# A change to a kernel

A Trainium2 kernel in raw Bass. Each change is traced through the code before it is run; then its result is given, and at the end why.

## The inputs

The reference program's inputs, by name, type and shape:

~~~text
x: float32 [6250, 256]
src: int32 [200000]
dst: int32 [200000]
edge_weight: float32 [200000]
L0_gnn_W: float32 [256, 256]
L0_mix_Wq: float32 [256, 256]
L0_mix_Wkv: float32 [512, 256]
L0_mix_Wproj: float32 [256, 256]
L0_mix_bproj: float32 [256]
L0_ffn_W_fx: float32 [256, 512]
L0_ffn_b_fx: float32 [512]
L0_ffn_W_x: float32 [256, 512]
L0_ffn_b_x: float32 [512]
L0_ffn_W_slice: float32 [64, 64]
L0_ffn_b_slice: float32 [64]
L0_ffn_W_q: float32 [64, 64]
L0_ffn_W_k: float32 [64, 64]
L0_ffn_W_v: float32 [64, 64]
L0_ffn_W_out: float32 [512, 256]
L0_ffn_b_out: float32 [256]
L0_ffn_temperature: float32 [1, 8, 1, 1]
L1_gnn_c1_w1: float32 [256, 256]
L1_gnn_c1_b1: float32 [256]
L1_gnn_c1_w2: float32 [256, 256]
L1_gnn_c1_b2: float32 [256]
L1_gnn_c1_g: float32 [256]
L1_gnn_c1_b: float32 [256]
L1_gnn_bn1_g: float32 [256]
L1_gnn_bn1_b: float32 [256]
L1_gnn_c2_w1: float32 [256, 256]
L1_gnn_c2_b1: float32 [256]
L1_gnn_c2_w2: float32 [256, 256]
L1_gnn_c2_b2: float32 [256]
L1_gnn_c2_g: float32 [256]
L1_gnn_c2_b: float32 [256]
L1_gnn_bn2_g: float32 [256]
L1_gnn_bn2_b: float32 [256]
L1_mix_wq: float32 [256, 256]
L1_mix_wk: float32 [256, 256]
L1_mix_wv: float32 [256, 256]
L1_mix_wo: float32 [256, 256]
L1_mix_bo: float32 [256]
L1_mix_ln_k_g: float32 [64]
L1_mix_ln_k_b: float32 [64]
L1_mix_ln_v_g: float32 [64]
L1_mix_ln_v_b: float32 [64]
L1_ffn_gamma: float32 [256]
L1_ffn_beta: float32 [256]
L1_ffn_Wr: float32 [256, 8]
L1_ffn_br: float32 [8]
L1_ffn_W1: float32 [8, 256, 512]
L1_ffn_b1: float32 [8, 512]
L1_ffn_W2: float32 [8, 512, 256]
L1_ffn_b2: float32 [8, 256]
~~~

## The kernel

This version passes the check below. Parts that the changes do not touch are left out, as marked.

~~~python
import concourse.bass as bass
from concourse import mybir
from contextlib import ExitStack, contextmanager
F32 = mybir.dt.float32
I32 = mybir.dt.int32
I16 = mybir.dt.int16
BF16 = mybir.dt.bfloat16
ALU = mybir.AluOpType
ACT = mybir.ActivationFunctionType
AX = mybir.AxisListType
P = 128
NODES = 6250
EDGES = 200000
C = 256
KC = C // P
TILES = -(-NODES // P)
LAST = NODES - (TILES - 1) * P
PADDED = TILES * P
SUB = 8
TRIPS = -(-EDGES // (P * SUB * 4))
GROUPS = 4 * TRIPS
WINDOW = 64
MARGIN = 32
HYBRID_TRIPS = 25
SUPERS = HYBRID_TRIPS + 1
VISITS = 4 * HYBRID_TRIPS
CHUNKS = 4 * SUPERS
DUOS = 15
DUO_CODES = 2 * TILES
DUO_COLS = CHUNKS * DUOS
DUO_ROUND = 120
# ... lines 32 to 37 left out
VIRTUAL = 4 * SLOTS
FIRST_DENSE = NODES - SUPERS * VIRTUAL
# ... lines 40 to 46 left out
SLOT_TILES = (2 * PADDED + EXPERTS * (P - 1)) // P
# ... lines 48 to 64 left out
def pipelined(engine, head, tail, ahead=1, middle=None, late=None):
    def heads(t, u, i):
# ... lines 67 to 145 left out
def stage(nc):
    sems = []
    with ExitStack() as ctx:
        def sem(name):
            sems.append(ctx.enter_context(nc.semaphore(name)))
            return sems[-1]
        sb = lambda name, shape, dt=F32: ctx.enter_context(nc.sbuf_tensor(name, shape, dt))
        pb = lambda name, shape=(P, 512), dt=F32: ctx.enter_context(nc.psum_tensor(name, list(shape), dt))
# ... lines 154 to 159 left out
def at(buf, t):
    if isinstance(t, int):
        return buf[:, t, :]
    return buf[:, bass.ds(t, 1), :].rearrange("p a n -> p (a n)")
def nodes(k, t, tiles=1):
    return k.sums_t[:, :, t * P:(t + tiles) * P] if isinstance(t, int) else k.sums_t[:, :, bass.ds(t * P, tiles * P)]
def setup_stage(nc, k):
# ... lines 167 to 194 stand in the diff
        near = sb("near", [P, NEAR])
        within = sb("within", [P, NEAR])
        covered = sb("covered", [P, COLS])
        src_high = sb("src_high", [P, COLS])
        src_low = sb("src_low", [P, COLS])
        spans = sb("spans", [P, VISITS + 2 * GROUPS])
        least = sb("least", [P, 5])
# ... lines 202 to 215 stand in the diff
        by_chunk = lambda ap: ap.rearrange("p (g k) -> p g k", k=SUB)
        pieces = [(0, VISITS)] + [(VISITS + b * GROUPS + f, min(P, GROUPS - f)) for b in range(2) for f in (0, P)]
        batches = [(f, b) for b in range(0, R, 4) for f in range(3)]
# ... lines 219 to 232 stand in the diff
                sp.dma_start(k.late_dram[1], src_low[:, :]).then_inc(s_stored, 16)
                sp.wait_ge(s_duo_copied, len(batches))
                sp.dma_start(k.duo_dram[0], code_t[:, :]).then_inc(s_stored, 16)
                sp.dma_start(k.duo_dram[1], low_t[:, :]).then_inc(s_stored, 16)
                sp.dma_start(k.duo_weight, weight_t[:, :]).then_inc(s_stored, 16)
                sp.wait_ge(s_x, 16)
                sp.wait_ge(s_stored, 96)
            @block.gpsimd
# ... lines 241 to 256 stand in the diff
                               allow_small_or_imprecise_dtypes=True).then_inc(s_iota, 1)
                nc.gpsimd.memset(k.half[:, :], -0.5).then_inc(s_half, 1)
                nc.gpsimd.iota(k.window_id[:, :], pattern=[[1, WINDOW]], base=0, channel_multiplier=0,
                               allow_small_or_imprecise_dtypes=True)
                nc.gpsimd.iota(k.low_id[:, :, :], pattern=[[1, P], [0, DUOS]], base=0, channel_multiplier=0,
# ... lines 262 to 301 stand in the diff
                nc.vector.tensor_scalar(part[:, 1, :], src[:, :], 7, None, ALU.arith_shift_right).then_inc(s_src_part, 1)
                dve.wait_ge(s_node, 1)
                nc.vector.tensor_scalar(near[:, :], node[:, 0:NEAR], float(FIRST_DENSE), FAR, ALU.is_ge, ALU.mult).then_inc(s_node, 1)
                dve.wait_ge(s_src_part, 2)
                nc.vector.tensor_copy(src_low[:, :], part[:, 0, :]).then_inc(s_src_part, 1)
# ... lines 307 to 312 stand in the diff
                nc.vector.tensor_scalar(part[:, 0, :], dst[:, :], 1, None, ALU.arith_shift_right).then_inc(s_src_part, 1)
                dve.wait_ge(s_node, 3)
                nc.vector.tensor_reduce(spans[:, 0:VISITS], by_chunk(near[:, :]), AX.X, ALU.min).then_inc(s_spans, 1)
                dve.wait_ge(s_src_part, 5)
                nc.vector.tensor_copy(pair, part[:, 0, :]).then_inc(s_node, 1)
                nc.vector.memset(covered[:, 0:1], 1.0).then_inc(s_node, 1)
                dve.wait_ge(s_node, 5)
                nc.vector.tensor_tensor(covered[:, 1:COLS], pair[:, 1:COLS], pair[:, 0:COLS - 1], ALU.is_gt).then_inc(s_node, 1)
                dve.wait_ge(s_turned, 1)
                nc.vector.tensor_reduce(least[0:VISITS, 0:1], turned[0:VISITS, 0:P], AX.X, ALU.min).then_inc(s_v, 1)
                dve.wait_ge(s_v, 1)
                nc.vector.tensor_scalar(over[0:VISITS, 0, :], least[0:VISITS, 0:1].to_broadcast([VISITS, P]), float(PADDED), None, ALU.min).then_inc(s_over, 1)
                dve.wait_ge(s_node, 6)
                nc.vector.scalar_tensor_tensor(covered[:, :], node[:, :], float(FIRST_DENSE), covered[:, :], ALU.is_ge, ALU.mult).then_inc(s_node, 1)
                dve.wait_ge(s_node, 7)
                nc.vector.scalar_tensor_tensor(covered[:, :], node[:, :], float(NODES), covered[:, :], ALU.is_ge, ALU.max).then_inc(s_node, 1)
                dve.wait_ge(s_wide, 1)
                nc.vector.tensor_scalar(k.bounds[0:1, 0:VISITS], wide_ps[0:1, 0:VISITS], float(MARGIN), None, ALU.add)
                nc.vector.tensor_tensor(by_chunk(within[:, :]), by_chunk(near[:, :]), wide_ps[:, 0:VISITS].unsqueeze(2).to_broadcast([P, VISITS, SUB]), ALU.subtract).then_inc(s_left, 1)
                dve.wait_ge(s_left, 1)
                dve.wait_ge(s_node, 8)
                nc.vector.scalar_tensor_tensor(covered[:, 0:NEAR], within[:, :], float(WINDOW), covered[:, 0:NEAR], ALU.is_lt, ALU.max).then_inc(s_node, 1)
                dve.wait_ge(s_node, 9)
                left = pair
                for b, (far, op) in enumerate(((FAR, ALU.min), (-FAR, ALU.max))):
                    first = VISITS + b * GROUPS
                    nc.vector.scalar_tensor_tensor(left[:, :], covered[:, :], far, node[:, :], ALU.mult, ALU.add).then_inc(s_node, 1)
                    dve.wait_ge(s_node, 10 + 2 * b)
# ... lines 341 to 347 stand in the diff
                duo_within = duo_dst.bitcast(F32)
                dve.wait_ge(s_iota, 3)
                nc.vector.tensor_scalar(duo_i[:, :, :], duo_src, 7, None, ALU.arith_shift_right).then_inc(s_duo, 1)
                nc.vector.tensor_copy(duo_within, duo_dst).then_inc(s_duo, 1)
                dve.wait_ge(s_duo, 1)
                nc.vector.tensor_scalar(duo_src, duo_src, P - 1, None, ALU.bitwise_and).then_inc(s_duo, 1)
# ... lines 354 to 356 left out
                nc.vector.tensor_tensor(duo_within, duo_within, duo_node[:, :].unsqueeze(2).to_broadcast([DUO_ROUND, R, P]), ALU.subtract).then_inc(s_duo, 1)
                dve.wait_ge(s_duo, 5)
                nc.vector.scalar_tensor_tensor(duo_high, duo_within, float(TILES), duo_high, ALU.mult, ALU.add).then_inc(s_duo, 1)
                nc.vector.tensor_scalar(duo_inside, duo_within, 2.0, None, ALU.is_lt).then_inc(s_duo, 1)
                dve.wait_ge(s_duo, 7)
                nc.vector.scalar_tensor_tensor(duo_high, duo_high, float(NO_CODE - CENTRE), duo_inside, ALU.add, ALU.mult).then_inc(s_duo, 1)
                dve.wait_ge(s_duo, 8)
                nc.vector.tensor_scalar(duo_high, duo_high, float(-NO_CODE), None, ALU.add).then_inc(s_codes, 1)
                dve.wait_ge(s_turned, 2)
                for n, (first, size) in enumerate(pieces[1:]):
                    nc.vector.tensor_reduce(least[0:size, n + 1:n + 2], turned[0:size, n * P:(n + 1) * P], AX.X, ALU.min if n < 2 else ALU.max).then_inc(s_v, 1)
                dve.wait_ge(s_v, 5)
                for n, (first, size) in enumerate(pieces[1:]):
                    limit = (float(PADDED), ALU.min) if n < 2 else (-1.0, ALU.max)
                    nc.vector.tensor_scalar(over[0:size, n + 1, :], least[0:size, n + 1:n + 2].to_broadcast([size, P]), limit[0], None, limit[1]).then_inc(s_over, 1)
                dve.wait_ge(s_wide, 2)
                lowest = wide_ps[:, 0:GROUPS]
                nc.vector.tensor_scalar(k.bounds[0:1, VISITS:VISITS + GROUPS], lowest[0:1, :], float(MARGIN), None, ALU.add).then_inc(s_v, 1)
                nc.vector.tensor_scalar(k.bounds[0:1, VISITS + GROUPS:VISITS + 2 * GROUPS], wide_ps[0:1, GROUPS:2 * GROUPS], float(MARGIN + 1), None, ALU.add).then_inc(s_v, 1)
                nc.vector.tensor_tensor(by_chunk(node[:, :]), by_chunk(node[:, :]), lowest.unsqueeze(2).to_broadcast([P, GROUPS, SUB]), ALU.subtract).then_inc(s_node, 1)
                nc.vector.tensor_scalar(src_high[:, :], src_high[:, :], float(-CENTRE), None, ALU.add).then_inc(s_node, 1)
                dve.wait_ge(s_node, 15)
                nc.vector.scalar_tensor_tensor(node[:, :], node[:, :], float(TILES), src_high[:, :], ALU.mult, ALU.add).then_inc(s_node, 1)
# ... lines 380 to 401 left out
                step(nc.vector.tensor_scalar(k.late_next[:, n + 1:n + 2], row[:, 2, 0:1], 0.0, float(n), ALU.mult, ALU.add))
                dve.wait_ge(s_r, 2)
                nc.vector.tensor_tensor(k.norm[:, :], root[:, :], linked[:, :], ALU.mult).then_inc(s_r, 1)
            @block.scalar
            def _(act):
                for n, (f, first) in enumerate(batches):
                    act.wait_ge(s_duo_turned, n + 1)
                    cols = slice(first * DUO_ROUND, min(first + 4, R) * DUO_ROUND)
                    out = (code_t, low_t, weight_t)[f]
# ... lines 411 to 436 stand in the diff
                    return nc.tensor.transpose(wide_ps[:, at:at + size], over[0:size, n, :], k.ident[0:size, 0:size])
                pe.wait_ge(s_spans, 1)
                nc.tensor.transpose(turned[0:VISITS, 0:P], spans[:, 0:VISITS], k.ident[:, :]).then_inc(s_turned, 1)
# ... lines 440 to 443 left out
                for n, (first, size) in enumerate(pieces[1:]):
                    last = nc.tensor.transpose(turned[0:size, n * P:(n + 1) * P], spans[:, first:first + size], k.ident[:, :])
                last.then_inc(s_turned, 1)
                pe.wait_ge(s_codes, 2)
                for n, (f, first) in enumerate(batches):
                    if n >= 4:
                        pe.wait_ge(s_duo_copied, n - 3)
                    rounds = range(first, min(first + 4, R))
# ... lines 452 to 462 left out
class Gather:
    def __init__(self, nc, k, name, weighted, turn, sb, pb, sem):
# ... lines 465 to 472 left out
        self.s_free = [sem(f"{name}_slots_free{j}") for j in range(2)]
        self.s_turn, self.s_equal, self.s_hot, self.s_total, self.s_by_node, self.s_turned, self.s_added = (sem(f"{name}_{n}") for n in (
            "gather_turn", "equal_ready", "hot_ready", "total_ready", "total_copied", "total_turned", "total_added"))
    def load_edges(self, sp, i, b):
        k = self.k
        for j in range(2):
            sp.wait_ge(self.s_free[j], 2 * i + b + 1)
        half = 2 * i + b
        edges = k.ins["edges"][half] if isinstance(half, int) else k.ins["edges"][bass.ds(half, 1), :, :, :].rearrange("a p f m -> (a p) f m")
        sp.dma_start(self.edge[b][:, :, :], edges).then_inc(self.s_edge[b], 16)
        sp.dma_start(self.within[b][:, :], k.within_dram[:, steps_of(half, 16)]).then_inc(self.s_edge[b], 16)
    def gather(self, pool):
        nc, k = self.nc, self.k
        with pool.Fori(0, HYBRID_TRIPS) as i:
            for b in range(2):
                pool.wait_ge(self.s_edge[b], 32 * i + 32)
                for j in range(2):
                    pool.wait_ge(self.s_free[j], 2 * i + b + 2)
                    pool.sem_inc(self.s_turn, 1)
                    for m in range(SUB):
                        nc.gpsimd.indirect_dma_start(
                            out=self.rows[:, j, m, :], out_offset=None, in_=k.table,
                            in_offset=bass.IndirectOffsetOnAxis(ap=self.edge[b][:, 0, SUB * j + m:SUB * j + m + 1], axis=0),
                        ).then_inc(k.s_rows[j], 16)
    def make_hot(self, dve, i, n):
        nc, b, j = self.nc, n // 2, n % 2
        mine = slice(SUB * j, SUB * (j + 1))
# ... lines 500 to 507 left out
        if self.weighted:
            equal.then_inc(self.s_equal, 1)
            dve.wait_ge(self.s_equal, 4 * i + n + 1)
            weight = self.edge[b][:, 2, mine].bitcast(F32).unsqueeze(2).to_broadcast(shape)
# ... lines 512 to 547 left out
class Dense:
# ... lines 549 to 559 left out
        self.uses, self.before = ((0, 1, 0, 1), (-2, -1, 0, 1)) if weighted else ((0, 1, 2, 0), (-1, -3, -2, 0))
# ... lines 561 to 563 left out
        self.low_hot = [by_sub() for u in range(1 if weighted else 3)]
        self.code = sb(f"{name}_code", [P, 4 * DUOS], BF16)
        self.low = sb(f"{name}_low", [P, 4 * DUOS], BF16)
        self.weight = sb(f"{name}_weight", [P, 4 * DUOS]) if weighted else None
# ... lines 568 to 574 left out
        self.s_part = [sem(f"{name}_part_loaded{q}") for q in range(4)]
        self.s_meta, self.s_low, self.s_piece, self.s_hot, self.s_bank, self.s_block, self.s_out, self.s_by_slot, self.s_turned = (sem(f"{name}_{n}") for n in (
            "codes_loaded", "low_ready", "pieces_ready", "dense_hot", "bank_built", "block_copied", "dense_out", "by_slot_copied", "by_slot_turned"))
    FIRST_BANK = 9
    def load_codes(self, sp, s):
        k = self.k
        sp.wait_ge(self.s_hot, 4 * s + 1)
        mine = steps_of(s, 4 * DUOS)
# ... lines 583 to 586 left out
    def save_block(self, sp, s):
        sp.wait_ge(self.s_block, 12 * s + 15)
        block = self.block.rearrange("p t v -> p (t v)")
        blocks = self.k.blocks_dram
        kept = blocks[s] if isinstance(s, int) else blocks[bass.ds(s, 1), :, :].rearrange("a p n -> (a p) n")
        sp.dma_start(kept, block).then_inc(self.s_saved, 16)
    def load_part(self, sp, s, q):
        first, last = self.CUTS[q] * VIRTUAL, self.CUTS[q + 1] * VIRTUAL
        blocks = self.k.blocks_dram
# ... lines 596 to 613 left out
    def make_hot(self, dve, s, c):
# ... lines 615 to 622 left out
        low_hot = self.low_hot[0 if self.weighted else u]
        mine = slice(c * DUOS, (c + 1) * DUOS)
# ... lines 625 to 627 left out
        last = nc.vector.tensor_tensor(self.code_hot[u], self.k.code_id[:, 0:DUO_CODES].unsqueeze(1).to_broadcast(wide), self.code[:, mine].unsqueeze(2).to_broadcast(wide),
                                       ALU.is_equal)
# ... lines 630 to 668 left out
        first, last = self.CUTS[q], self.CUTS[q + 1]
# ... lines 670 to 688 left out
class Late:
# ... lines 690 to 697 left out
        self.left, self.low, self.weight = (cut(n) for f in range(3))
        self.block = cut(TILES * SLOT_W).rearrange("p (t v) -> p t v", v=SLOT_W)
        self.code_hot = cut(CODES * SUB).rearrange("p (j c) -> p j c", j=SUB)
        self.low_hot = cut(P * SUB).rearrange("p (c j) -> p c j", j=SUB)
        self.by_slot = cut(C)[0:SLOT_W]
        self.code = cut(SUB)
        self.s_load, self.s_v, self.s_p = (sem(f"{name}_late_{n}") for n in ("loaded", "vector", "tensor"))
# ... lines 705 to 732 left out
    def vector(self, dve, added):
        nc, k, d = self.nc, self.k, self.d
        def body(w, c, values):
            v, p, a = values
            mine = bass.ds(c * SUB, SUB)
# ... lines 738 to 779 left out
def hybrid_stage(nc, k, name, weighted, turn, sb, pb, sem, work, blocks=None):
# ... lines 781 to 783 left out
    PAIRS = TILES // 2
# ... lines 785 to 795 left out
    def of_tile(tiles, n, do, *args):
# ... lines 797 to 946 left out
def residents(nc, k, ctx):
    sb = lambda name, shape, dt=F32: ctx.enter_context(nc.sbuf_tensor(name, shape, dt))
    k.carried = ctx.enter_context(nc.semaphore("carried_waits"))
    k.s_rows = [ctx.enter_context(nc.semaphore(f"rows_gathered{j}")) for j in range(2)]
# ... lines 951 to 957 left out
    k.ident = sb("ident", [P, P])
    k.ones = sb("ones", [P, P])
    k.half = sb("half", [P, 1])
    k.zero_b = sb("zero_b", [P, P], BF16)
# ... lines 962 to 970 left out
    k.bn_shift = sb("bn_shift", [P, KC])
    k.gather_from = sb("gather_from", [P, SLOT_TILES], I32)
    k.add_to = sb("add_to", [P, SLOT_TILES], I32)
    k.slot = sb("slot", [P, TILES, 2], I32)
    k.expert_of = sb("expert_of", [P, SLOT_TILES], I32)
    k.s_taken = [ctx.enter_context(nc.semaphore(f"expert_rows_gathered{b}")) for b in range(ROW_BUFFERS)]
    k.s_record = ctx.enter_context(nc.semaphore("records_gathered"))
    k.s_sum = ctx.enter_context(nc.semaphore("expert_rows_added"))
    k.s_weights = ctx.enter_context(nc.semaphore("expert_weights_loaded"))
    k.mix1 = k.mix0
    k.s_back = [ctx.enter_context(nc.semaphore(f"rows_back{r}")) for r in range(TILES // BACK)]
def wide_residents(nc, k, ctx):
    k.wide = wide = ctx.enter_context(nc.sbuf_tensor("wide", [P, TILES * 2 * C + KC * (MARGIN + WINDOW)], F32))
    n = KC * (MARGIN + PADDED + WINDOW)
# ... lines 985 to 1004 left out
def row_scale(nc, pool, k, s_step, s_rstd):
    pool.wait_ge(s_step, MOMENTS)
    nc.gpsimd.tensor_tensor(k.rstd[:, :], k.moment[:, 0, :], k.half[:, 0:1].to_broadcast([P, TILES]), ALU.pow).then_inc(s_rstd, 1)
# ... lines 1008 to 1022 left out
def keys_stage(nc, k):
    with stage(nc) as (sb, pb, sem):
# ... lines 1025 to 1032 left out
        blocks = sb("ky_blocks", [P, P])
        ctx_t = sb("ky_ctx_t", [P, KC, P])
        turned = [pb(f"ky_turned{u}") for u in range(2)]
# ... lines 1036 to 1045 left out
        with nc.Block() as block:
# ... lines 1047 to 1105 left out
            def _(pe):
# ... lines 1107 to 1123 left out
                def products(t, u, rows):
# ... lines 1125 to 1128 left out
                    for a in range(KC):
                        half = slice(a * P, (a + 1) * P)
                        last = nc.tensor.matmul(context[:, half], val[u][0:rows, half], key[u][0:rows, half], start=False, stop=stop,
                                                skip_group_check=True)
# ... lines 1133 to 1157 left out
        self.turned, self.query = first[:, 0:C], first[:, C:2 * C]
# ... lines 1159 to 1184 left out
        sp.dma_start(self.x[u][:, :], tile_rows(self.k.ins["x_in"], t)).then_inc(self.s_x_in[u], 16)
# ... lines 1186 to 1259 left out
def first_update_stage(nc, k):
    PART = 7
    with stage(nc) as (sb, pb, sem):
# ... lines 1263 to 1267 left out
        s_agg, s_out, s_x, s_stats, s_step, s_rstd = (
# ... lines 1269 to 1317 left out
def slice_weights_stage(nc, k):
    with stage(nc) as (sb, pb, sem):
# ... lines 1320 to 1331 left out
        with nc.Block() as block:
# ... lines 1333 to 1359 left out
            def _(pe):
                pe.wait_ge(s_w, 80)
                pe.wait_ge(s_wide, 1)
                for q in range(4):
                    cols = slice(q * P, (q + 1) * P)
# ... lines 1365 to 1368 left out
def slices_stage(nc, k, token, logits):
    with stage(nc) as (sb, pb, sem):
# ... lines 1371 to 1378 left out
        turned = [pb(f"sw_turned{u}") for u in range(2)]
# ... lines 1380 to 1468 left out
def slice_attention(nc, k, token, ps):
    with stage(nc) as (sb, pb, sem):
# ... lines 1471 to 1493 left out
        V, T = 20, 8
        with nc.Block() as block:
# ... lines 1496 to 1554 left out
            def _(pe):
                pe.wait_ge(s_w, 80)
                for q in range(4):
                    base = 2 + V * q
# ... lines 1559 to 1581 left out
def second_update_stage(nc, k):
    with stage(nc) as (sb, pb, sem):
# ... lines 1584 to 1586 left out
        turned = [pb(f"su_turned{u}") for u in range(2)]
        out = [pb(f"su_out{u}") for u in range(2)]
        s_w, s_kept = (sem(f"su_{n}") for n in ("bias_loaded", "x_stored"))
        s_soft, s_turned, s_copied, s_out, s_add, s_x, s_stats, s_step, s_rstd = (sem(f"su_{n}") for n in (
# ... lines 1591 to 1658 left out
        self.turned = self.kv_ps[:, 0:C]
# ... lines 1660 to 1752 left out
        turned = [pb(f"ta_turned{u}") for u in range(2)]
# ... lines 1754 to 1818 left out
def attention_matrix(nc, k, keys, banks):
# ... lines 1820 to 1828 left out
    with stage(nc) as (sb, pb, sem):
# ... lines 1830 to 1841 left out
        half = by_half(cut(KC * C))
        s_w, s_v, s_p, s_col, s_diag, s_sums = (sem(f"am_{n}") for n in ("weights_loaded", "vector_steps", "tensor_steps", "key_sums_copied", "key_sums_spread", "key_sums_ready"))
        with nc.Block() as block:
# ... lines 1845 to 1853 left out
            def _(dve):
# ... lines 1855 to 1860 left out
                for a in range(KC):
                    part = slice(a * P, (a + 1) * P)
# ... lines 1863 to 1925 left out
def convolve_stage(nc, k, name, w2_in, b2_in, gamma1, beta1, gamma2, beta2, scale, shift, last=False):
    CHUNK = 448
    CHUNKS = PADDED // CHUNK
    SHORT = NODES - (CHUNKS - 1) * CHUNK
    chunk = lambda c: k.sums_t[:, :, c * CHUNK:(c + 1) * CHUNK] if isinstance(c, int) else k.sums_t[:, :, bass.ds(c * CHUNK, CHUNK)]
    with stage(nc) as (sb, pb, sem):
# ... lines 1932 to 1982 left out
        with nc.Block() as block:
            @block.scalar
            def _(act):
                for c in range(CHUNKS):
                    for a in range(KC):
                        part = chunk(c)[:, a, :]
# ... lines 1989 to 2055 left out
        self.turned, self.out = bank[:, 0:C], spare[:, 0:C]
# ... lines 2057 to 2060 left out
        self.s_turned, self.s_t, self.s_out, self.s_x, self.s_bias = (sem(f"as_{n}") for n in (
            "row_turned", "turned_copied", "out_ready", "out_added", "bias_added"))
# ... lines 2063 to 2116 left out
def third_update_stage(nc, k, scale, shift):
    with stage(nc) as (sb, pb, sem):
        h_t = [sb(f"tu_h_t{u}", [P, KC, P]) for u in range(2)]
        res = [sb(f"tu_res{u}", [P, C]) for u in range(2)]
        turned = [pb(f"tu_turned{u}") for u in range(2)]
# ... lines 2122 to 2165 left out
def router_stage(nc, k):
    E = EXPERTS
# ... lines 2168 to 2171 left out
    with stage(nc) as (sb, pb, sem):
# ... lines 2173 to 2180 left out
        turned = [pb(f"ro_turned{u}") for u in range(2)]
# ... lines 2182 to 2184 left out
        s_x, s_z, s_zg, s_xn, s_turned, s_xt, s_lg, s_logit = (sem(f"ro_{n}") for n in (
# ... lines 2186 to 2248 left out
def place_rows(nc, k, logit, cut):
    E = EXPERTS
    wide3 = [P, TILES, E]
    with stage(nc) as (sb, pb, sem):
# ... lines 2253 to 2256 left out
        before = sb("pl_before", [P, P])
        full = sb("pl_full", [P, E])
        full_i = sb("pl_full_i", [P, 2, E], I32)
        base = sb("pl_base", [P, 2, E])
# ... lines 2261 to 2266 left out
        with nc.Block() as block:
# ... lines 2268 to 2274 left out
            def _(dve):
# ... lines 2276 to 2299 left out
                tile_sums = in_tile[:, 0:TILES * E].rearrange("p (t e) -> p t e", e=E)
# ... lines 2301 to 2334 left out
            def _(pool):
# ... lines 2336 to 2339 left out
                nc.gpsimd.affine_select(out=before[:, :], in_=before[:, :], compare_op=ALU.is_ge, fill=1.0, base=0,
                                        pattern=[[-1, P]], channel_multiplier=1).then_inc(s_c, 1)
# ... lines 2342 to 2365 left out
def invert_stage(nc, k):
    ROUND = 7
    PAIRS = 2 * ROUND
    ROUNDS = TILES // ROUND
    T = SLOT_TILES
# ... lines 2371 to 2375 left out
    with stage(nc) as (sb, pb, sem):
# ... lines 2377 to 2381 left out
        low = [cut(P * PAIRS // 2).bitcast(BF16).rearrange("p (m s) -> p m s", m=PAIRS) for u in range(2)]
        lane = cut(2)
        tiles = cut(TILES).bitcast(BF16)[:, 0:2 * TILES]
        part = cut(4 * TILES).bitcast(I32).rearrange("p (f n) -> p f n", f=2)
# ... lines 2386 to 2389 left out
        sums, turned = pb("iv_sums"), pb("iv_turned")
        s_const, s_part, s_split, s_hot, s_low, s_ready, s_used, s_sum, s_copied, s_turned, s_step = (sem(f"iv_{n}") for n in (
            "constants", "slots_split", "parts_rounded", "hot_ready", "low_ready", "round_ready", "round_multiplied", "sums_ready", "sums_copied", "sums_turned", "index_steps"))
        slots = k.slot[:, :, :].rearrange("p t r -> p (t r)")
        with nc.Block() as block:
# ... lines 2395 to 2403 left out
            def _(dve):
# ... lines 2405 to 2410 left out
                for r in range(ROUNDS):
                    u = r % 2
                    mine = slice(r * PAIRS, (r + 1) * PAIRS)
# ... lines 2414 to 2462 left out
def multiply_stage(nc, k):
# ... lines 2464 to 2468 left out
    B = ROW_BUFFERS
    with stage(nc) as (sb, pb, sem):
# ... lines 2471 to 2477 left out
        turned = [pb(f"ex_turned{u}") for u in range(2)]
# ... lines 2479 to 2486 left out
        with nc.Block() as block:
# ... lines 2488 to 2494 left out
            def _(pool):
                def gather(t):
                    nc.gpsimd.indirect_dma_start(out=rows[t % B], out_offset=None, in_=k.expert_rows,
                                                 in_offset=bass.IndirectOffsetOnAxis(ap=k.gather_from[:, t:t + 1], axis=0)).then_inc(k.s_taken[t % B], 16)
# ... lines 2499 to 2509 left out
            def _(act):
                start_at_two(act, s_rows_t, s_hid)
                def copy_turned(t, b):
# ... lines 2513 to 2515 left out
                    nc.scalar.activation(rows_t[u].rearrange("p a n -> p (a n)"), turned[u][:, 0:C], ACT.Copy).then_inc(s_rows_t, 1)
# ... lines 2517 to 2523 left out
            def _(dve):
# ... lines 2525 to 2527 left out
                def add_bias(t, b):
# ... lines 2529 to 2533 left out
                    nc.vector.tensor_tensor(pre[u], up[u][:, :], b1[:, bass.ds(e, 1), :].rearrange("p a n -> p (a n)"), ALU.add).then_inc(s_pre, 1)
# ... lines 2535 to 2539 left out
                def finish(t, b):
# ... lines 2541 to 2543 left out
                    nc.vector.tensor_tensor(biased[u], down[u][:, 0:C], b2[:, bass.ds(e, 1), :].rearrange("p a n -> p (a n)"), ALU.add).then_inc(s_biased, 1)
# ... lines 2545 to 2547 left out
                    nc.vector.tensor_scalar(y[u], biased[u], rows[b][:, bass.ds(C + e, 1)], None, ALU.mult).then_inc(s_y, 1)
                interleaved_by_four(dve, SLOT_TILES, nothing, add_bias, copy_hidden, finish)
            @block.tensor
            def _(pe):
# ... lines 2552 to 2571 left out
                def turn_hidden(t, b):
# ... lines 2573 to 2575 left out
                    for f in range(FT):
                        last = nc.tensor.transpose(hid_turned[u][:, f * P:(f + 1) * P], hid[u][:, f * P:(f + 1) * P], k.ident[:, :])
                    last.then_inc(s_ht, 1)
                def multiply_down(t, b):
                    u = b % 2
                    e = pe.snap(which[u], min_val=0, max_val=EXPERTS - 1)
                    ready(pe, s_hid_t, t)
                    free(pe, s_biased, t)
                    for f in range(FT):
                        last = nc.tensor.matmul(down[u][:, 0:C], hid_t[u][:, f, :], w2[:, bass.ds(e, 1), f, :].rearrange("p a n -> p (a n)"),
# ... lines 2586 to 2592 stand in the diff
        "L1_gnn_c1_w1", "L1_gnn_c1_b1", "L1_gnn_c1_w2", "L1_gnn_c2_w1", "L1_gnn_c2_b1", "L1_gnn_c2_w2", "bn_rows",
        "L1_mix_wq", "L1_mix_wkvT", "L1_mix_woT", "L1_mix_bo", "key_g2", "key_b2", "val_gb2",
        "L1_ffn_gamma", "L1_ffn_beta", "L1_ffn_Wr", "L1_ffn_br", "L1_ffn_W1", "L1_ffn_b1", "L1_ffn_W2", "L1_ffn_b2"]
def gps_two_layers(nc, ins, out):
    k = Core()
    k.ins = ins
    k.out = out
    k.table = nc.dram_tensor("table", [PADDED, C], F32).ap()
    k.expert_rows = nc.dram_tensor("expert_rows", [PADDED, ROW], F32).ap()
# ... lines 2602 to 2608 stand in the diff
    k.blocks_dram = nc.dram_tensor("adjacency_blocks", [SUPERS, P, TILES * VIRTUAL], F32).ap()
    k.late_dram = nc.dram_tensor("late_codes", [2, P, GROUPS * SUB], F32).ap()
    bn = [k.ins["bn_rows"][i] for i in range(10)]
    with ExitStack() as ctx:
        residents(nc, k, ctx)
        setup_stage(nc, k)
        wide_residents(nc, k, ctx)
# ... lines 2616 to 2619 left out
        with ExitStack() as ffn:
            k.w_slice = ffn.enter_context(nc.sbuf_tensor("w_slice", [P, KC, 2 * C], F32))
            k.b_slice = ffn.enter_context(nc.sbuf_tensor("b_slice", [P, 2 * C], F32))
# ... lines 2623 to 2636 left out
def kernel(**inputs):
# ... lines 2638 to 2641 left out
    def by_column(a, fill):
        flat = np.full(GROUPS * SUB * P, fill, a.dtype)
        flat[:EDGES] = a
        return flat.reshape(GROUPS * SUB, P)
# ... lines 2646 to 2650 left out
    def blocks(n):
        return np.kron(np.eye(P // n, dtype=np.float32), np.ones((n, n), np.float32))
    src, dst, weight = (by_column(a, f) for a, f in ((i["src"], 0), (i["dst"], PADDED - 1), (i["edge_weight"], 0)))
    edges = np.stack([a.view(np.int32).reshape(2 * TRIPS, 16, P) for a in (src, dst, weight)], 1)[:2 * HYBRID_TRIPS]
    records = np.zeros((EDGES + P, 3), np.int32)
    records[EDGES:, 0] = 1 << 20
    for f, a in enumerate((i["dst"], i["src"], i["edge_weight"])):
        records[:EDGES, f] = np.ascontiguousarray(a).view(np.int32)
    x = np.zeros((PADDED, C), i["x"].dtype)
# ... lines 2660 to 2666 stand in the diff
        "temperature": i["L0_ffn_temperature"].reshape(-1),
        "bn_rows": np.stack([channels(i["L1_gnn_" + n]) for n in ("c1_b2", "c1_g", "c1_b", "bn1_g", "bn1_b", "c2_b2", "c2_g", "c2_b", "bn2_g", "bn2_b")]),
        "L1_mix_wkvT": np.concatenate([i["L1_mix_wk"].T, i["L1_mix_wv"].T], 1), "L1_mix_woT": i["L1_mix_wo"].T,
        "key_g2": np.tile(i["L1_mix_ln_k_g"], 2), "key_b2": np.tile(i["L1_mix_ln_k_b"], 2),
        "val_gb2": np.stack([np.tile(i["L1_mix_ln_v_g"], 2), np.tile(i["L1_mix_ln_v_b"], 2)], 1),
    }
    arrays = {n: np.ascontiguousarray(arrays.get(n, i.get(n))) for n in _INS}
    nc = bacc.Bacc("TRN2", target_bir_lowering=False, num_devices=1)
    ins = {n: nc.dram_tensor(f"in_{n}", a.shape, mybir.dt.from_np(a.dtype), kind="ExternalInput").ap() for n, a in arrays.items()}
    out = nc.dram_tensor("out", (NODES, C), F32, kind="ExternalOutput").ap()
# ... lines 2677 to 2679 left out
~~~

## The check

Each version is built for the chip and then run in the instruction-level simulator with its race detector on. The run must end, and the outputs must be finite and agree with the reference within bounds. A version can fail by a data race, a semaphore race, a deadlock, NaN or inf, wrong values, a read of memory that it has not written, or a refusal by the build. The simulator fills memory that was never written with NaN and refuses most reads of bytes that still belong to an earlier tile.

## Change 1, to the kernel above

~~~diff
--- before.py
+++ after.py
@@ -167,28 +167,34 @@
     COLS = GROUPS * SUB
     NEAR = VISITS * SUB
     R = DUO_ROUNDS
+    BATCH = 7
     with stage(nc) as (sb, pb, sem):
         dst = sb("dst", [P, COLS], I32)
         src = sb("src", [P, COLS], I32)
         part = sb("part", [P, 2, COLS], I32)
-        low = sb("low", [P, COLS], BF16)
-        high = sb("high", [P, COLS], BF16)
-        count_b = sb("count_b", [P, P, 16], BF16)
-        low_hot = [sb(f"low_hot{u}", [P, P, 16], BF16) for u in range(2)]
-        high_hot = [sb(f"high_hot{u}", [P, TILES, 16], BF16) for u in range(2)]
-        deg = sb("deg", [P, 2, TILES])
+        code_t = sb("code_t", [P, DUO_COLS], BF16)
+        low_t = sb("low_t", [P, DUO_COLS], BF16)
+        heads_i = sb("heads_i", [P, COLS], I32)
+        heads = sb("heads", [P, COLS])
+        below = sb("below", [P, COLS], BF16)
+        node_id = sb("node_id", [P, TILES])
+        column = sb("column", [P, TILES])
+        column_i = sb("column_i", [P, TILES], I32)
+        inner = sb("inner", [P, TILES])
+        in_column = sb("in_column", [P, TILES, P], I32)
+        first_edge = sb("first_edge", [P, TILES])
+        start_after = sb("start_after", [TILES, P])
+        deg_t = sb("deg_t", [TILES, P])
+        deg = sb("deg", [P, TILES])
         root = sb("root", [P, TILES])
         linked = sb("linked", [P, TILES])
-        before = sb("before", [P, P])
-        of_tile = sb("of_tile", [TILES, P])
         start = sb("start", [TILES, P])
         by_round = sb("by_round", [R, DUO_ROUND, 2])
         duo_start = sb("duo_start", [DUO_ROUND, R], I32)
         duo_node = sb("duo_node", [DUO_ROUND, R])
-        record = sb("record", [DUO_ROUND, R, P, 3], I32)
+        record = in_column[:, :, :].rearrange("p t e -> p (t e)")[0:DUO_ROUND, 0:3 * R * P].rearrange("p (r e f) -> p r e f", r=R, f=3)
         duo_i = sb("duo_i", [DUO_ROUND, R, P], I32)
         duo = [sb(f"duo_{n}", [DUO_ROUND, R, P]) for n in ("high", "low")]
-        code_t, low_t = low[:, 0:DUO_COLS], high[:, 0:DUO_COLS]
         weight_t = dst[:, 0:DUO_COLS].bitcast(F32)
         node = sb("node", [P, COLS])
         pair = src[:, :].bitcast(F32)
@@ -202,14 +208,14 @@
         over = sb("over", [P, 5, P])
         row = sb("row", [1, 3, GROUPS])
         key = [sb(f"key{u}", [1, GROUPS + 1]) for u in range(2)]
-        deg_ps, start_ps, turned, wide_ps = pb("deg_ps"), pb("start_ps"), pb("turned"), pb("wide_ps")
+        start_ps, turned, wide_ps = pb("start_ps"), pb("turned"), pb("wide_ps")
         duo_ps = [pb(f"duo_ps{b}") for b in range(4)]
-        s_load, s_src, s_x, s_zero, s_const, s_iota, s_before = (sem(n) for n in (
-            "dst_loaded", "src_loaded", "x_loaded", "zeroed", "const_ready", "iota_ready", "before_ready"))
-        s_part, s_lh, s_hot, s_free, s_deg, s_degs, s_r, s_half = (sem(n) for n in (
-            "parts_int", "parts_ready", "hot_ready", "hot_free", "deg_ready", "deg_copied", "root_ready", "half_ready"))
-        s_tile, s_of_tile, s_first, s_start, s_there, s_by_round, s_by_duo, s_duo_start = (sem(n) for n in (
-            "tile_sums", "tile_sums_copied", "starts_ready", "starts_copied", "starts_stored", "starts_by_round", "starts_by_duo", "duo_starts"))
+        s_load, s_heads_in, s_src, s_x, s_zero, s_const, s_iota = (sem(n) for n in (
+            "dst_loaded", "heads_loaded", "src_loaded", "x_loaded", "zeroed", "const_ready", "iota_ready"))
+        s_heads, s_below, s_column, s_column_i, s_inner, s_edge_step, s_after, s_deg_t, s_deg, s_degs, s_r, s_half = (sem(n) for n in (
+            "heads_ready", "heads_counted", "columns_ready", "columns_whole", "inner_counted", "first_edges", "starts_after", "degrees_ready", "degrees_turned", "deg_copied", "root_ready", "half_ready"))
+        s_first, s_start, s_there, s_by_round, s_by_duo, s_duo_start = (sem(n) for n in (
+            "starts_ready", "starts_copied", "starts_stored", "starts_by_round", "starts_by_duo", "duo_starts"))
         s_duo, s_codes, s_duo_turned, s_duo_copied, s_stored = (sem(n) for n in ("duo_steps", "duo_codes", "duo_turned", "duo_copied", "codes_stored"))
         s_src_part, s_node, s_v, s_spans, s_turned, s_over, s_wide, s_left = (sem(n) for n in (
             "src_parts", "node_steps", "late_steps", "spans_ready", "spans_turned", "bounds_spread", "bounds_turned", "left_ready"))
@@ -219,14 +225,18 @@
         with nc.Block() as block:
             @block.sync
             def _(sp):
+                sp.dma_start(heads_i[:, :], k.ins["dst_cols"][0].partition_broadcast(P)).then_inc(s_heads_in, 16)
                 sp.dma_start(dst[:, :], k.ins["dst_cols"]).then_inc(s_load, 16)
                 sp.dma_start(src[:, :], k.ins["src_cols"]).then_inc(s_src, 16)
                 sp.dma_start(k.x[:, :, :], k.ins["x_in"].rearrange("(t p) c -> p t c", p=P)).then_inc(s_x, 16)
                 sp.wait_ge(s_start, 1)
-                sp.dma_start(k.start_dram, start[:, :]).then_inc(s_there, 16)
-                sp.wait_ge(s_there, 16)
-                starts = k.start_dram.rearrange("t p -> (t p)")[FIRST_DENSE:NODES]
+                flat = k.start_dram.rearrange("t p -> (t p)")
+                sp.dma_start(k.start_dram[0:TILES], start[:, :]).then_inc(s_there, 16)
+                sp.dma_start(k.start_dram[TILES:TILES + 1], k.ones[0:1, :]).then_inc(s_there, 16)
+                sp.wait_ge(s_there, 32)
+                starts = flat[FIRST_DENSE:NODES]
                 sp.dma_start(by_round[:, :, :], starts.rearrange("(r p two) -> r p two", p=DUO_ROUND, two=2)).then_inc(s_by_round, 16)
+                sp.dma_start(start_after[:, :], flat[1:PADDED + 1].rearrange("(t p) -> t p", p=P)).then_inc(s_after, 16)
                 sp.wait_ge(s_left, 2)
                 sp.dma_start(k.within_dram, within[:, :]).then_inc(s_stored, 16)
                 sp.dma_start(k.late_dram[0], node[:, :]).then_inc(s_stored, 16)
@@ -241,16 +251,13 @@
             def _(pool):
                 nc.gpsimd.memset(k.ident[:, :], 0.0).then_inc(s_zero, 1)
                 nc.gpsimd.memset(k.ones[:, :], 1.0).then_inc(s_const, 1)
-                nc.gpsimd.memset(before[:, :], 0.0).then_inc(s_zero, 1)
-                pool.wait_ge(s_zero, 2)
+                pool.wait_ge(s_zero, 1)
                 nc.gpsimd.affine_select(out=k.ident[:, :], in_=k.ident[:, :], compare_op=ALU.not_equal, fill=1.0, base=0,
                                         pattern=[[-1, P]], channel_multiplier=1).then_inc(s_const, 1)
-                nc.gpsimd.iota(count_b[:, :, :], pattern=[[1, P], [0, 16]], base=0, channel_multiplier=0,
+                nc.gpsimd.iota(node_id[:, :], pattern=[[P, TILES]], base=0, channel_multiplier=1,
                                allow_small_or_imprecise_dtypes=True).then_inc(s_iota, 1)
                 nc.gpsimd.memset(k.zero_wide[:, :], 0.0)
                 nc.gpsimd.memset(k.zero_b[:, :], 0.0).then_inc(s_const, 1)
-                nc.gpsimd.affine_select(out=before[:, :], in_=before[:, :], compare_op=ALU.is_ge, fill=1.0, base=0,
-                                        pattern=[[-1, P]], channel_multiplier=1).then_inc(s_before, 1)
                 nc.gpsimd.iota(key[0][:, :], pattern=[[1, GROUPS + 1]], base=0, channel_multiplier=0,
                                allow_small_or_imprecise_dtypes=True).then_inc(s_iota, 1)
                 nc.gpsimd.iota(duo_node[:, :], pattern=[[2 * DUO_ROUND, R]], base=FIRST_DENSE, channel_multiplier=2,
@@ -262,40 +269,44 @@
                                allow_small_or_imprecise_dtypes=True)
                 nc.gpsimd.iota(k.code_id[:, :], pattern=[[1, CODES]], base=-CENTRE, channel_multiplier=0,
                                allow_small_or_imprecise_dtypes=True)
-                pool.wait_ge(s_degs, 2)
-                pool.wait_ge(s_half, 1)
-                nc.gpsimd.tensor_tensor(root[:, :], deg[:, 1, :], k.half[:, 0:1].to_broadcast([P, TILES]), ALU.pow).then_inc(s_r, 1)
+                for b in range(TILES // BATCH):
+                    pool.wait_ge(s_column_i, b + 1)
+                    for t in range(b * BATCH, (b + 1) * BATCH):
+                        nc.gpsimd.indirect_dma_start(out=in_column[:, t, :], out_offset=None, in_=k.ins["dst_rows"],
+                                                     in_offset=bass.IndirectOffsetOnAxis(ap=column_i[:, t:t + 1], axis=0)).then_inc(k.s_record, 16)
                 pool.wait_ge(s_duo_start, 1)
                 for r in range(R):
                     nc.gpsimd.indirect_dma_start(out=record[:, r, :, :].rearrange("p e f -> p (e f)"), out_offset=None, in_=k.ins["records"],
                                                  in_offset=bass.IndirectOffsetOnAxis(ap=duo_start[:, r:r + 1], axis=0)).then_inc(k.s_record, 16)
+                pool.wait_ge(s_degs, 1)
+                pool.wait_ge(s_half, 1)
+                nc.gpsimd.tensor_tensor(root[:, :], deg[:, :], k.half[:, 0:1].to_broadcast([P, TILES]), ALU.pow).then_inc(s_r, 1)
             @block.vector
             def _(dve):
-                dve.wait_ge(s_load, 16)
-                nc.vector.tensor_scalar(part[:, 0, :], dst[:, :], P - 1, None, ALU.bitwise_and).then_inc(s_part, 1)
-                nc.vector.tensor_scalar(part[:, 1, :], dst[:, :], 7, None, ALU.arith_shift_right).then_inc(s_part, 1)
-                dve.wait_ge(s_part, 2)
-                nc.vector.tensor_copy(low[:, :], part[:, 0, :]).then_inc(s_lh, 1)
-                nc.vector.tensor_copy(high[:, :], part[:, 1, :]).then_inc(s_lh, 1)
-                dve.wait_ge(s_lh, 2)
+                dve.wait_ge(s_heads_in, 16)
+                nc.vector.tensor_copy(heads[:, :], heads_i[:, :]).then_inc(s_heads, 1)
+                dve.wait_ge(s_heads, 1)
                 dve.wait_ge(s_iota, 1)
-                with dve.Fori(0, TRIPS) as i:
-                    for u in range(2):
-                        cols = bass.ds(32 * i + 16 * u, 16)
-                        dve.wait_ge(s_free, 2 * i + u + 1)
-                        nc.vector.tensor_tensor(low_hot[u][:, :, :], count_b[:, :, :],
-                                                low[:, cols].unsqueeze(1).to_broadcast([P, P, 16]), ALU.is_equal)
-                        nc.vector.tensor_tensor(high_hot[u][:, :, :], count_b[:, 0:TILES, :],
-                                                high[:, cols].unsqueeze(1).to_broadcast([P, TILES, 16]),
-                                                ALU.is_equal).then_inc(s_hot, 1)
-                dve.wait_ge(s_deg, 1)
-                nc.vector.tensor_copy(deg[:, 0, :], deg_ps[:, 0:TILES]).then_inc(s_degs, 1)
-                nc.vector.tensor_scalar(deg[:, 1, :], deg_ps[:, 0:TILES], 1.0, None, ALU.max).then_inc(s_degs, 1)
-                nc.vector.tensor_scalar(linked[:, :], deg_ps[:, 0:TILES], 0.0, None, ALU.is_gt).then_inc(s_r, 1)
-                dve.wait_ge(s_tile, 1)
-                nc.vector.tensor_copy(of_tile[:, :], start_ps[0:TILES, 0:P]).then_inc(s_of_tile, 1)
+                for b in range(TILES // BATCH):
+                    mine = slice(b * BATCH, (b + 1) * BATCH)
+                    for t in range(b * BATCH, (b + 1) * BATCH):
+                        if t > 0:
+                            dve.wait_ge(s_below, t)
+                        nc.vector.tensor_scalar(below[:, :], heads[:, :], node_id[:, t:t + 1], 0.0, ALU.is_lt, ALU.add, accum_out=column[:, t:t + 1]).then_inc(s_below, 1)
+                    dve.wait_ge(s_below, (b + 1) * BATCH)
+                    nc.vector.tensor_scalar(column[:, mine], column[:, mine], -1.0, 0.0, ALU.add, ALU.max).then_inc(s_column, 1)
+                    dve.wait_ge(s_column, b + 1)
+                    nc.vector.tensor_copy(column_i[:, mine], column[:, mine]).then_inc(s_column_i, 1)
+                for t in range(TILES):
+                    dve.wait_ge(k.s_record, 16 * t + 16)
+                    if t > 0:
+                        dve.wait_ge(s_inner, t)
+                    nc.vector.tensor_scalar(below[:, 0:P], in_column[:, t, :], node_id[:, t:t + 1], 0.0, ALU.is_lt, ALU.add, accum_out=inner[:, t:t + 1]).then_inc(s_inner, 1)
+                dve.wait_ge(s_inner, TILES)
+                nc.vector.scalar_tensor_tensor(first_edge[:, :], column[:, :], float(P), inner[:, :], ALU.mult, ALU.add).then_inc(s_edge_step, 1)
                 dve.wait_ge(s_first, 1)
                 nc.vector.tensor_copy(start[:, :], start_ps[0:TILES, P:2 * P]).then_inc(s_start, 1)
+                dve.wait_ge(s_load, 16)
                 dve.wait_ge(s_src, 16)
                 nc.vector.tensor_copy(node[:, :], dst[:, :]).then_inc(s_node, 1)
                 nc.vector.tensor_scalar(part[:, 0, :], src[:, :], P - 1, None, ALU.bitwise_and).then_inc(s_src_part, 1)
@@ -307,6 +318,9 @@
                 nc.vector.tensor_copy(src_high[:, :], part[:, 1, :]).then_inc(s_src_part, 1)
                 dve.wait_ge(s_node, 2)
                 nc.vector.tensor_tensor(near[:, :], near[:, :], node[:, 0:NEAR], ALU.add).then_inc(s_node, 1)
+                dve.wait_ge(s_after, 16)
+                dve.wait_ge(s_start, 1)
+                nc.vector.tensor_tensor(deg_t[:, :], start_after[:, :], start[:, :], ALU.subtract).then_inc(s_deg_t, 1)
                 dve.wait_ge(s_by_duo, 1)
                 nc.vector.tensor_copy(duo_start[:, :], start_ps[0:DUO_ROUND, 2 * P:2 * P + R]).then_inc(s_duo_start, 1)
                 dve.wait_ge(s_src_part, 4)
@@ -341,7 +355,10 @@
                     nc.vector.tensor_reduce(spans[:, first:first + GROUPS], by_chunk(left[:, :]), AX.X, op).then_inc(s_node, 1)
                     dve.wait_ge(s_node, 11 + 2 * b)
                 dve.sem_inc(s_spans, 1)
-                dve.wait_ge(k.s_record, 16 * R)
+                dve.wait_ge(s_deg, 1)
+                nc.vector.tensor_scalar(deg[:, :], start_ps[:, 3 * P:3 * P + TILES], 1.0, None, ALU.max).then_inc(s_degs, 1)
+                nc.vector.tensor_scalar(linked[:, :], start_ps[:, 3 * P:3 * P + TILES], 0.0, None, ALU.is_gt).then_inc(s_r, 1)
+                dve.wait_ge(k.s_record, 16 * (TILES + R))
                 duo_high, duo_low = (d[:, :, :] for d in duo)
                 duo_inside = duo_i[:, :, :].bitcast(F32)
                 duo_dst, duo_src = record[:, :, :, 0], record[:, :, :, 1]
@@ -411,26 +428,13 @@
                     nc.scalar.activation(out[:, cols], duo_ps[n % 4][:, 0:cols.stop - cols.start], ACT.Copy).then_inc(s_duo_copied, 1)
             @block.tensor
             def _(pe):
-                pe.sem_inc(s_free, 2)
                 pe.wait_ge(s_const, 3)
-                nc.tensor.matmul(deg_ps[:, 0:TILES], k.zero_b[:, :], k.zero_b[:, 0:TILES], start=True, stop=False, skip_group_check=True)
-                with pe.Fori(0, TRIPS) as i:
-                    for u in range(2):
-                        pe.wait_ge(s_hot, 2 * i + u + 1)
-                        for m in range(16):
-                            last = nc.tensor.matmul(deg_ps[:, 0:TILES], low_hot[u][:, :, m], high_hot[u][:, :, m],
-                                                    start=False, stop=False, skip_group_check=True)
-                        last.then_inc(s_free, 1)
-                nc.tensor.matmul(deg_ps[:, 0:TILES], k.zero_b[:, :], k.zero_b[:, 0:TILES], start=False, stop=True,
-                                 skip_group_check=True).then_inc(s_deg, 1)
-                pe.wait_ge(s_degs, 1)
-                pe.wait_ge(s_before, 1)
-                nc.tensor.matmul(start_ps[0:TILES, 0:P], deg[:, 0, :], k.ones[:, :], start=True, stop=True).then_inc(s_tile, 1)
-                pe.wait_ge(s_of_tile, 1)
-                nc.tensor.matmul(start_ps[0:TILES, P:2 * P], deg[:, 0, :], before[:, :], start=True, stop=False)
-                nc.tensor.matmul(start_ps[0:TILES, P:2 * P], before[0:TILES, 0:TILES], of_tile[:, :], start=False, stop=True).then_inc(s_first, 1)
+                pe.wait_ge(s_edge_step, 1)
+                nc.tensor.transpose(start_ps[0:TILES, P:2 * P], first_edge[:, :], k.ident[:, :]).then_inc(s_first, 1)
                 pe.wait_ge(s_by_round, 16)
                 nc.tensor.transpose(start_ps[0:DUO_ROUND, 2 * P:2 * P + R], by_round[:, :, 0], k.ident[0:R, 0:R]).then_inc(s_by_duo, 1)
+                pe.wait_ge(s_deg_t, 1)
+                nc.tensor.transpose(start_ps[:, 3 * P:3 * P + TILES], deg_t[:, :], k.ident[0:TILES, 0:TILES]).then_inc(s_deg, 1)
                 def spread(n):
                     first, size = pieces[n]
                     at = 0 if n == 0 else first - VISITS
@@ -2586,7 +2590,7 @@
                                                 start=(f == 0), stop=(f == FT - 1))
                     last.then_inc(s_down, 1)
                 interleaved_by_four(pe, SLOT_TILES, turn_rows, multiply_up, turn_hidden, multiply_down)
-_INS = ["x_in", "edges", "dst_cols", "src_cols", "weight_cols", "records", "blocks32", "blocks64",
+_INS = ["x_in", "edges", "dst_cols", "dst_rows", "src_cols", "weight_cols", "records", "blocks32", "blocks64",
         "L0_gnn_W", "L0_mix_WqT", "L0_mix_WkvT", "L0_mix_WprojT", "L0_mix_bproj",
         "L0_ffn_W_fx", "L0_ffn_b_fx", "L0_ffn_W_xT", "L0_ffn_b_x4", "pair_slice", "b_slice8", "pair_qkv", "L0_ffn_W_out", "L0_ffn_b_out",
         "temperature",
@@ -2602,7 +2606,7 @@
     k.sum_dram = nc.dram_tensor("summed_rows", [PADDED + P, C], F32).ap()
     k.normed = nc.dram_tensor("normed_rows", [PADDED, C], F32).ap()
     k.x_dram = nc.dram_tensor("x_rows", [PADDED, C], F32).ap()
-    k.start_dram = nc.dram_tensor("first_edges", [TILES, P], F32).ap()
+    k.start_dram = nc.dram_tensor("first_edges", [TILES + 1, P], F32).ap()
     k.within_dram = nc.dram_tensor("dst_in_window", [P, VISITS * SUB], F32).ap()
     k.duo_dram = nc.dram_tensor("duo_codes", [2, P, DUO_COLS], BF16).ap()
     k.duo_weight = nc.dram_tensor("duo_weights", [P, DUO_COLS], F32).ap()
@@ -2660,7 +2664,7 @@
     x[:NODES] = i["x"]
     channels = lambda a: a.reshape(KC, P).T
     arrays = {
-        "x_in": x, "edges": edges.transpose(0, 3, 1, 2), "dst_cols": dst.T, "src_cols": src.T, "weight_cols": weight.T, "records": records, "blocks32": blocks(32), "blocks64": blocks(64),
+        "x_in": x, "edges": edges.transpose(0, 3, 1, 2), "dst_cols": dst.T, "dst_rows": dst, "src_cols": src.T, "weight_cols": weight.T, "records": records, "blocks32": blocks(32), "blocks64": blocks(64),
         "L0_mix_WqT": i["L0_mix_Wq"].T, "L0_mix_WkvT": i["L0_mix_Wkv"].T, "L0_mix_WprojT": i["L0_mix_Wproj"].T,
         "L0_ffn_W_xT": i["L0_ffn_W_x"].T, "L0_ffn_b_x4": i["L0_ffn_b_x"].reshape(4, P).T, "pair_slice": twice(i["L0_ffn_W_slice"]),
         "b_slice8": np.tile(i["L0_ffn_b_slice"], SH), "pair_qkv": np.stack([twice(i["L0_ffn_W_" + n]) for n in "qkv"]),
~~~

### Trace

1. Hunks in order.
 - Buffers: `low`, `high`, `count_b`, the one-hots, `before` and `of_tile` go. `code_t`, `low_t`, `heads_i`, `heads`, `below`, `node_id`, `column`, `column_i`, `inner`, `in_column`, `first_edge`, `start_after` and `deg_t` arrive. `deg` loses a dimension, and `record` becomes a view of `in_column`.
 - PSUM: `deg_ps` goes; `start_ps` gains columns 3P to 3P+49.
 - Semaphores: new `s_heads_in`, `s_below`, `s_column_i`, `s_inner`, `s_after`, `s_deg_t` and others; `k.s_record` gains 49 increments of 16.
 - Sync: loads heads, stores a 50th row of `start_dram`, loads `start_after`.
 - Pool: `node_id` iota, 49 column gathers, root after the records.
 - Vector: counting replaces the one-hot loop; `deg_t` is placed before `duo_start`; degrees move later.
 - Tensor: three transposes into `start_ps`.
 - Host: `dst_rows`, and a `start_dram` of `[TILES + 1, P]`.

2. Sizes. TILES = 49, PADDED = 6272, TRIPS = 49, GROUPS = 196, COLS = 1568. DUO_COLS = 104 × 15 = 1560, which at 120 per round gives 13 rounds, taken as R (its own line is left out). 13 × 240 = 3120 dense nodes.
 The record view needs 3 × 13 × 128 = 4992 of the 6272 ints per partition, so it fits. BATCH = 7 divides 49 exactly.

3. Is the algorithm right? `dst_cols[0]` holds the dst of every 128th edge, 1568 heads. For a node, `column` counts heads below it, less 1, floored at 0. `inner` counts entries below it in that column.
 With count 0, column 0 gives inner 0 and first edge 0. With count 5, column 4 gives 4·128 + inner. This is the first edge of the node if edges are sorted by dst, as the record gathers by start already need. Values stay below 200704, exact in fp32. The index is at most 1567, inside `dst_rows`. Values close.

4. Degrees. `flat[1:PADDED + 1]` reads 6272 elements, the last being row 49's first, written from `k.ones`. Node 6271 gets a finite, negative degree, clamped to 1 by `max` and made 0 by `is_gt`. It is padding. `s_there` is waited on at 32, the sum of both stores, so no partial count arises. `k.ones` is ready: `s_start` descends from `s_first`, issued after `pe.wait_ge(s_const, 3)`.

5. Vector dependencies in counting. `below` is rewritten each t; `dve.wait_ge(s_below, t)` orders that. At t=0 nothing precedes; at t=24 the value is 24; at the last, t=48, it is 48. Then `s_column` and `s_column_i` go 1..7. Pool waits `s_column_i` at b+1 before using each seven indices. `node_id` carries the first `s_iota` increment, and vector waits for 1. These close.
 The accumulator destination is fp32, and the stream output of ones and zeros is exact in bf16. Int32 `in_column` against an fp32 pointer scalar is converted on load, so the operand is legal.

6. Can the wait on each column gather be met by another gather? Pool issues
 `nc.gpsimd.indirect_dma_start(out=in_column[:, t, :], ...).then_inc(k.s_record, 16)`
 for t = 0..48, with only `s_column_i` between batches. Vector publishes all seven batches without waiting for any gather. So at least seven, and up to 49, gathers can be in flight on this one semaphore.
 Vector then does `dve.wait_ge(k.s_record, 16 * t + 16)` and reads `in_column[:, t, :]`.
 At t=0 the threshold is 16. The Trainium skill's DMA page says the 16 SDMA engines each post +1 as they finish independently, and that with two DMAs sharing a semaphore the wait can pass on a later DMA's early completions. For example 12 engines from gather 0 plus 4 from gather 1 make 16, while four engines' share of gather 0 is missing.
 At t=24 the threshold is 400, with gathers 25..48 possibly contributing. Only at t=48, with 784, is the count the total: the record gathers cannot add yet, since `s_duo_start` depends on vector passing this loop.

7. Does something restore the order? One issuing queue gives start order; the DMA page says completion across engines is not ordered. No wait in Pool on a gather separates one gather from the next. The printed code elsewhere keeps separate semaphores per buffer, such as `k.s_taken[t % B]` and `k.s_back` per round, and the removed wait on `s_record` was for the total only. So waits t = 0..47 can be met by different increments. This is a semaphore race, with the read of `in_column` unprotected behind it.

8. Does aliasing `record` on `in_column` hurt? The record gathers wait for `s_duo_start`, which follows `s_start`, `s_first`, `s_edge_step` and `dve.wait_ge(s_inner, TILES)`. All reads have finished and the total 784 was reached, so the overwrite is ordered. The final wait is 16·(49+13) = 992, again a total.

9. `start_ps` bank. The first transpose is read by the `start` copy before the by-round transpose, because `by_round` comes through `s_start`. Next tensor issues the by-round transpose, which increments `s_by_duo`, then `pe.wait_ge(s_deg_t, 1)` and the `deg_t` transpose into the same bank.
 Vector issues the `deg_t` subtraction first, then `dve.wait_ge(s_by_duo, 1)` and the copy of `start_ps[0:DUO_ROUND, 2 * P:2 * P + R]`. Does anything hold the second transpose until that copy ends? `s_deg_t` was incremented before the copy was issued, and tensor does not wait for `s_duo_start`.
 So a TensorE write on partitions 0..127 and a VectorE read on partitions 0..119 may meet in one bank. The PSUM page calls that a collision even at disjoint columns. This is a second fault, of the data race kind.

10. Remaining places. `deg` is written after `s_deg`, and root waits `s_degs` at 1, its single increment. `linked` and root bring `s_r` to 2, as before the change. `s_load` is now waited on before `node`. `s_free` and `s_before` waits vanish along with their increments. No cycle: the gathers need only vector's counting, and the records need starts.
 Space grows by several KiB per partition, and the residents are partly left out, so a total cannot be formed.

11. Weighing. Two orders are missing: the partial counts on `k.s_record`, and the `start_ps` bank shared by the last transpose and the `duo_start` copy. The first is met earlier, at t=0, and is present with seven gathers in flight whatever the timing. The second comes later in the same stage. The forecast is a semaphore race at the `in_column` waits, with a bank race as the alternative report.

Verdict before the run: it fails with a semaphore race (chance of passing: 6 in 100).

### Result

The version failed with a semaphore race.

~~~text
SemaphoreRace: DVE (I-418) waits for semaphore $107 records_gathered >= 16, which can be met by Pool (I-92) (incremented it to 16) and also by Pool (I-220) (incremented it to 672): on hardware the wait may pass after either.
~~~

## Trying a fix

Steps 6 and 7 found it: DVE (I-418) is the t = 0 wait at 16 on `records_gathered`, and Pool gathers I-92 and I-220 (672 = 16·42) may both meet it. Waiting for all 49 gathers fixes the count. Step 9's `start_ps` overlap gets a wait on `s_duo_start`.

~~~diff
--- before.py
+++ after.py
@@ -298,6 +298,6 @@
                     dve.wait_ge(s_column, b + 1)
                     nc.vector.tensor_copy(column_i[:, mine], column[:, mine]).then_inc(s_column_i, 1)
+                dve.wait_ge(k.s_record, 16 * TILES)
                 for t in range(TILES):
-                    dve.wait_ge(k.s_record, 16 * t + 16)
                     if t > 0:
                         dve.wait_ge(s_inner, t)
@@ -435,4 +435,5 @@
                 nc.tensor.transpose(start_ps[0:DUO_ROUND, 2 * P:2 * P + R], by_round[:, :, 0], k.ident[0:R, 0:R]).then_inc(s_by_duo, 1)
                 pe.wait_ge(s_deg_t, 1)
+                pe.wait_ge(s_duo_start, 1)
                 nc.tensor.transpose(start_ps[:, 3 * P:3 * P + TILES], deg_t[:, :], k.ident[0:TILES, 0:TILES]).then_inc(s_deg, 1)
                 def spread(n):
~~~

The count 784 is the sum of all 49 column gathers. The record gathers wait for `s_duo_start`, which follows the inner loop, so they cannot add to it; 992 is again a total. The new tensor wait closes no cycle, because the `duo_start` copy needs only the earlier by-round transpose. No memory is added. The remaining risk is a fault hidden so far, such as one in a left-out line that uses `k.s_record`. Chance of passing: 84 in 100.

The patched version passed the check.

The run confirms that the total of 784 ends the reported race; the patched version was not run on a chip. It cures the race with more order than column 0 needs: counting in early columns no longer overlaps later gathers. The run does not prove the `s_duo_start` wait alone. "needs only the earlier by-round transpose" is too narrow: the copy also stands behind `dve.wait_ge(s_after, 16)`, which needs no later transpose.

## Why change 1 failed

Rule, from the Trainium skill's DMA page: with several DMAs in flight on one semaphore, a partial count does not say which DMA has landed. Before the change, the printed stage had only the record gathers on `k.s_record`, waited for by their total, `16 * R`. The PSUM rule is that two engines must not meet in one bank and quadrant, even at disjoint columns; before, no printed line of tensor wrote to `start_ps` after the by-round transpose.

A chip could be harmed too: by the DMA page the 16 engines finish independently, so vector could count stale or partly landed columns and get wrong first edges (not run).

The trace in hindsight. Step 6 decided it, with the t = 0 threshold of 16 and no wait on a gather before it; step 7 ruled out queue order as a cure. The deciding sums hold: 400 at t = 24, 784 after 49 gathers, 992 = 16 × 62, 4992 of 6272 ints.

Step 2 took R = 13 from a left-out line, and step 10 left the space total open; the passing run of the patched version, which adds no buffer, settles that space suffices.

The second fault in step 9, a transpose into `start_ps` unordered with the `duo_start` copy, was not reported by the failing run. Code and PSUM page support it. The patched version orders the two with a tensor wait on `s_duo_start`, but no run tried the version without that wait once the semaphore race was gone.

To carry over. Where a change puts many gathers on one semaphore and waits for each by a running count, check whether later gathers can be issued before that wait. If they can, and nothing holds them until the counted gathers have finished, the running count does not prove that a given gather landed. Wait for the total of all increments that can come before that wait passes, as 784 is here although the semaphore later reaches 992, or give the gathers in flight semaphores of their own.
